# Fused P/Q/U projection into one PSUM product with one Vector evacuation, and a single software pipeline for the second half of each layer

A Trainium2 kernel in raw Bass, reviewed for correctness before it was run.

## The reference

~~~python
import numpy as np
import jax
import jax.numpy as jnp
def _softmax(x, axis=-1):
    return jax.nn.softmax(x, axis=axis)
def _gelu(x):
    return jax.nn.gelu(x, approximate=True)
def _silu(x):
    return jax.nn.silu(x)
def _sigmoid(x):
    return jax.nn.sigmoid(x)
def _layernorm(x, axis=-1, eps=1e-05):
    m = jnp.mean(x, axis=axis, keepdims=True)
    v = jnp.var(x, axis=axis, keepdims=True)
    return (x - m) / jnp.sqrt(v + eps)
def _scatter_add(tgt, idx, src, axis=0):
    return tgt.at[idx].add(src)
def _segment_sum(src, seg, n):
    return jax.ops.segment_sum(src, seg, n)
kernel_name = 'mk_gnn_resnorm_d1_gnn_r32_9ddcfd'
def setup_inputs(seed: int=0):
    np.random.seed(seed)
    _w = jnp.asarray
    def _rec_inputs():
        import jax
        import jax.numpy as jnp
        _gk = jax.random.key(seed)
        x = -0.000202 + 1 * jax.random.normal(jax.random.fold_in(_gk, 1), (3125, 128), jnp.float32)
        _s = jax.random.randint(jax.random.fold_in(_gk, 2), (25000,), 0, 3125, jnp.int32)
        _d = jax.random.randint(jax.random.fold_in(_gk, 3), (25000,), 0, 3125, jnp.int32)
        _loop = jnp.arange(3125, dtype=jnp.int32)
        src = jnp.concatenate([_s, _d, _loop])
        dst = jnp.concatenate([_d, _s, _loop])
        _o = jnp.argsort(dst, stable=True)
        src = src[_o]
        dst = dst[_o]
        return (x, src, dst)
    x, src, dst = _rec_inputs()
    def _L0_gnn_setup():
        import jax, jax.numpy as jnp
        import numpy as np
        N_NODES = 50000
        N_EDGES = 12500
        D = 128
        NUM_LAYERS = 3
        DELTA = 4.0
        BN_EPS = 1e-05
        LN_EPS = 1e-05
        STD_EPS = 1e-30
        N_AGG = 4
        N_SCAL = 3
        def _pna_layer(h, src, dst, Mw, Mb, Uw, Ub, bn_g, bn_b, mix_w, mix_b):
            N = h.shape[0]
            msg = jnp.concatenate([h[src], h[dst]], axis=-1) @ Mw.T + Mb
            deg = jax.ops.segment_sum(jnp.ones((msg.shape[0],), msg.dtype), dst, num_segments=N)
            s1 = jax.ops.segment_sum(msg, dst, num_segments=N)
            s2 = jax.ops.segment_sum(msg * msg, dst, num_segments=N)
            mx = jax.ops.segment_max(msg, dst, num_segments=N)
            mn = jax.ops.segment_min(msg, dst, num_segments=N)
            degc = deg[:, None]
            mean = s1 / degc
            var = jax.nn.relu(s2 / degc - mean * mean)
            std = jnp.sqrt(var + STD_EPS)
            agg = jnp.concatenate([mx, mn, std, var], axis=-1)
            logd = jnp.log(deg + 1.0)[:, None]
            h_neigh = jnp.concatenate([agg, agg * (logd / DELTA), agg * (DELTA / logd)], axis=-1)
            u = jnp.concatenate([h, h_neigh], axis=-1) @ Uw.T + Ub
            u = u * jnp.sqrt(1.0 / N)
            mu = jnp.mean(u, axis=0)
            v = jnp.mean((u - mu) ** 2, axis=0)
            u = (u - mu) / jnp.sqrt(v + BN_EPS) * bn_g + bn_b
            out = jax.nn.leaky_relu(u @ mix_w.T + mix_b, 0.01)
            return out + h
        key = jax.random.key(seed)
        ks = jax.random.split(key, 8)
        L = NUM_LAYERS
        s = 0.05
        feat = jax.random.normal(ks[0], (N_NODES, D), jnp.float32)
        src = jax.random.randint(ks[1], (N_EDGES,), 0, N_NODES, dtype=jnp.int32)
        dst = jax.random.randint(ks[2], (N_EDGES,), 0, N_NODES, dtype=jnp.int32)
        u_in = (N_AGG * N_SCAL + 1) * D
        Mw = jax.random.normal(ks[3], (L, D, 2 * D), jnp.float32) * s
        Mb = jnp.zeros((L, D), jnp.float32)
        Uw = jax.random.normal(ks[4], (L, D, u_in), jnp.float32) * s
        Ub = jnp.zeros((L, D), jnp.float32)
        bn_g = jnp.ones((L, D), jnp.float32)
        bn_b = jnp.zeros((L, D), jnp.float32)
        mix_w = jax.random.normal(ks[5], (L, D, D), jnp.float32) * s
        mix_b = jnp.zeros((L, D), jnp.float32)
        ln_g = jnp.ones((L, D), jnp.float32)
        ln_b = jnp.zeros((L, D), jnp.float32)
        return dict(feat=feat, src=src, dst=dst, Mw=Mw, Mb=Mb, Uw=Uw, Ub=Ub, bn_g=bn_g, bn_b=bn_b, mix_w=mix_w, mix_b=mix_b, ln_g=ln_g, ln_b=ln_b)
    _L0_gnn_all = _L0_gnn_setup()
    _L0_gnn_in = {k: v for k, v in _L0_gnn_all.items() if k in ('Mw', 'Mb', 'Uw', 'Ub', 'bn_g', 'bn_b', 'mix_w', 'mix_b', 'ln_g', 'ln_b')}
    del _L0_gnn_all
    return {'x': x, 'src': src, 'dst': dst, 'L0_gnn_Mw': _L0_gnn_in['Mw'], 'L0_gnn_Mb': _L0_gnn_in['Mb'], 'L0_gnn_Uw': _L0_gnn_in['Uw'], 'L0_gnn_Ub': _L0_gnn_in['Ub'], 'L0_gnn_bn_g': _L0_gnn_in['bn_g'], 'L0_gnn_bn_b': _L0_gnn_in['bn_b'], 'L0_gnn_mix_w': _L0_gnn_in['mix_w'], 'L0_gnn_mix_b': _L0_gnn_in['mix_b'], 'L0_gnn_ln_g': _L0_gnn_in['ln_g'], 'L0_gnn_ln_b': _L0_gnn_in['ln_b']}
def reference(x, src, dst, L0_gnn_Mw, L0_gnn_Mb, L0_gnn_Uw, L0_gnn_Ub, L0_gnn_bn_g, L0_gnn_bn_b, L0_gnn_mix_w, L0_gnn_mix_b, L0_gnn_ln_g, L0_gnn_ln_b):
    import jax
    import jax.numpy as jnp
    def _L0_gnn_ref(feat, src, dst, Mw, Mb, Uw, Ub, bn_g, bn_b, mix_w, mix_b, ln_g, ln_b):
        import jax, jax.numpy as jnp
        import numpy as np
        N_NODES = 50000
        N_EDGES = 12500
        D = 128
        NUM_LAYERS = 3
        DELTA = 4.0
        BN_EPS = 1e-05
        LN_EPS = 1e-05
        STD_EPS = 1e-30
        N_AGG = 4
        N_SCAL = 3
        def _pna_layer(h, src, dst, Mw, Mb, Uw, Ub, bn_g, bn_b, mix_w, mix_b):
            N = h.shape[0]
            msg = jnp.concatenate([h[src], h[dst]], axis=-1) @ Mw.T + Mb
            deg = jax.ops.segment_sum(jnp.ones((msg.shape[0],), msg.dtype), dst, num_segments=N)
            s1 = jax.ops.segment_sum(msg, dst, num_segments=N)
            s2 = jax.ops.segment_sum(msg * msg, dst, num_segments=N)
            mx = jax.ops.segment_max(msg, dst, num_segments=N)
            mn = jax.ops.segment_min(msg, dst, num_segments=N)
            degc = deg[:, None]
            mean = s1 / degc
            var = jax.nn.relu(s2 / degc - mean * mean)
            std = jnp.sqrt(var + STD_EPS)
            agg = jnp.concatenate([mx, mn, std, var], axis=-1)
            logd = jnp.log(deg + 1.0)[:, None]
            h_neigh = jnp.concatenate([agg, agg * (logd / DELTA), agg * (DELTA / logd)], axis=-1)
            u = jnp.concatenate([h, h_neigh], axis=-1) @ Uw.T + Ub
            u = u * jnp.sqrt(1.0 / N)
            mu = jnp.mean(u, axis=0)
            v = jnp.mean((u - mu) ** 2, axis=0)
            u = (u - mu) / jnp.sqrt(v + BN_EPS) * bn_g + bn_b
            out = jax.nn.leaky_relu(u @ mix_w.T + mix_b, 0.01)
            return out + h
        N = feat.shape[0]
        loops = jnp.arange(N, dtype=src.dtype)
        src_sl = jnp.concatenate([src, loops])
        dst_sl = jnp.concatenate([dst, loops])
        h = feat
        for l in range(NUM_LAYERS):
            h = _pna_layer(h, src_sl, dst_sl, Mw[l], Mb[l], Uw[l], Ub[l], bn_g[l], bn_b[l], mix_w[l], mix_b[l])
            mu = jnp.mean(h, axis=-1, keepdims=True)
            v = jnp.mean((h - mu) ** 2, axis=-1, keepdims=True)
            h = (h - mu) / jnp.sqrt(v + LN_EPS) * ln_g[l] + ln_b[l]
            h = jax.nn.elu(h)
        return h
    x = _layernorm(x + _L0_gnn_ref(x, src, dst, L0_gnn_Mw, L0_gnn_Mb, L0_gnn_Uw, L0_gnn_Ub, L0_gnn_bn_g, L0_gnn_bn_b, L0_gnn_mix_w, L0_gnn_mix_b, L0_gnn_ln_g, L0_gnn_ln_b), axis=-1)
    return x
_drawn_inputs = setup_inputs
def setup_inputs(seed=0):
    import zlib
    import numpy as np
    out = dict(_drawn_inputs(seed))
    spreads = {'L0_gnn_Mb': (0.0, 0.8),
     'L0_gnn_Ub': (0.0, 0.8),
     'L0_gnn_bn_g': (1.0, 0.2),
     'L0_gnn_bn_b': (0.0, 0.1),
     'L0_gnn_mix_b': (0.0, 0.1),
     'L0_gnn_ln_g': (1.0, 0.2),
     'L0_gnn_ln_b': (0.0, 0.1)}
    factors = {}
    for name, (base, spread) in spreads.items():
        noise = np.random.default_rng([zlib.crc32(name.encode()), seed]).standard_normal(out[name].shape)
        drawn = base * np.exp(spread * noise) if base else spread * noise
        out[name] = jnp.asarray(drawn.astype(out[name].dtype))
    for name, factor in factors.items():
        out[name] = (out[name] * factor).astype(out[name].dtype)
    return out
~~~

## The kernel before

This version passed the check below.

Parts that the change does not touch are left out, as marked.

~~~python
import math
import concourse.bass as bass
from concourse import mybir
from contextlib import ExitStack
FP32 = mybir.dt.float32
BF16 = mybir.dt.bfloat16
I32 = mybir.dt.int32
ALU = mybir.AluOpType
ACT = mybir.ActivationFunctionType
AX = mybir.AxisListType
P = 128
class Signal:
    def __init__(self, sem, per_layer, before=0):
        self.sem, self.per_layer, self.before = sem, per_layer, before
    def at(self, layer, k):
        return layer * self.per_layer + (self.before + k)
class Chain:
    def __init__(self, eng, sem):
        self.eng, self.sem, self.n = eng, sem, 0
    def step(self, ins):
        ins.then_inc(self.sem, 1)
        self.n += 1
# ... lines 23 to 41 left out
def build(nc, x, src, dst, w_pqu, b_qu, w_u, w_mix, v_cols, out):
    N, D = x.shape
    L = w_mix.shape[0]
    E = src.shape[0]
    T = -(-N // P)
    NP = T * P
    LAST = N - (T - 1) * P
    EP, EC = 125, E // 125
    HC = 25
    HCH = EC // HC
    PLAN = slot_plan(N, E, T)
    KW = PLAN[0]
    STRIDE = 8
    WL = KW + STRIDE
    NW = -(-(E // STRIDE + 1) // 16) * 16
    SP_LEN = STRIDE * (NW - 1) + WL
    BINS = 64
    BB = BINS // 4
    GW = 4
    GROUPS = []
# ... lines 62 to 67 left out
    NG = len(GROUPS)
    R = 8
    SQ = 4
# ... lines 71 to 75 left out
    CH = [(c, min(4, T - c)) for c in range(0, T, 4)]
    NC = len(CH)
    INV_N = 1.0 / N
    BN_EPS, LN_EPS, STD_EPS, SLOPE, DELTA = 1e-5, 1e-5, 1e-30, 0.01, 4.0
    ctx = ExitStack()
    with ctx:
        def sb(name, shape, dt=FP32):
            return ctx.enter_context(nc.sbuf_tensor(name, shape, dt))
        def sem(name):
            return ctx.enter_context(nc.semaphore(name))
        src_pad = nc.dram_tensor("src_pad", [SP_LEN], I32).ap()
        windows = nc.dram_tensor("windows", [NW, WL], I32).ap()
        info_dram = nc.dram_tensor("info_by_rank", [NP, 4], I32).ap()
        p_table = nc.dram_tensor("p_table", [NP, D], FP32).ap()
# ... lines 90 to 120 left out
        self_w = sb("self_w", [P, T])
        rdeg = sb("rdeg", [P, T])
        amp = sb("amp", [P, T])
        att = sb("att", [P, T])
        x_r = sb("x_r", [P, T, D])
        hT = sb("hT", [P, NP])
        uT = sb("uT", [P, NP])
        pqu = sb("pqu", [P, T, 3, D])
        w_pqu_sb = sb("w_pqu_sb", [P, 3 * D])
        b_qu_sb = sb("b_qu_sb", [P, 2 * D])
        w_u_sb = sb("w_u_sb", [P, 4, 3 * D])
        w_mix_sb = sb("w_mix_sb", [P, D])
        v_sb = sb("v_sb", [P, 5])
        base = sb("base", [P, 3, T * D])
        flat = base[:, :, :].rearrange("p a f -> p (a f)")
        base_min, base_s1, base_s2 = (base[:, i, :].rearrange("p (t d) -> p t d", d=D) for i in range(3))
        carved = [0]
        def carve(n):
            at = carved[0]
# ... lines 140 to 157 left out
        G = sb("G", [P, R, GW * D])
# ... lines 159 to 176 left out
        ps = ctx.enter_context(nc.psum_tensor("ps", [P, 8, 512], FP32))
# ... lines 178 to 234 left out
        var_ps = Signal(sem("ln_variances"), NC)
        ln_log = Signal(sem("ln_logs"), NC)
        ln_sd = Signal(sem("ln_inverse_deviations"), NC)
        scaled = Signal(sem("ln_scaled"), NC)
        affine = Signal(sem("ln_affine"), NC)
        negpart = Signal(sem("negative_part"), NC)
        expd = Signal(sem("exponential"), NC)
        h_ready = Signal(sem("h_ready"), NC, before=NC)
        pqu_ps = Signal(sem("pqu_products"), T, before=T)
        p_copied = Signal(sem("p_copied"), T, before=T)
        qu_copied = Signal(sem("qu_copied"), T, before=T)
        p_scattered = Signal(sem("p_scattered"), 16 * T, before=16 * T)
        f_turned = sem("final_turned")
        f_added = sem("final_added")
        f_var = sem("final_variance")
        f_sd = sem("final_deviation")
        f_done = sem("final_done")
        f_out = [sem(f"outputs_scattered{i}") for i in range(2)]
        def rows_out(c):
            return 16 * sum(CH[i][1] for i in range(c % 2, c + 1, 2))
        block = ctx.enter_context(nc.Block())
        def hot(t):
            return slice(t * P, (t + 1) * P)
        def cols(c):
            t0, nt = CH[c]
            return slice(t0 * P, (t0 + nt) * P)
        def over_bins(ap):
            return ap.rearrange("p (q f) -> p q f", q=4)
        @block.sync
        def _(sp):
            sp.dma_start(dst_i[:, :], dst.rearrange("(p c) -> p c", p=EP)).then_inc(s_dst, 16)
            sp.wait_ge(s_const, 1)
            sp.dma_start(src_pad[0:E].rearrange("(p c) -> p c", p=EP),
                         src.rearrange("(p c) -> p c", p=EP)).then_inc(s_srcp, 16)
            sp.dma_start(src_pad[E:SP_LEN].rearrange("(a c) -> a c", a=1), zeros_i[:, :]).then_inc(s_srcp, 16)
            sp.dma_start(w_pqu_sb[:, :], w_pqu[0]).then_inc(s_wc, 16)
            sp.dma_start(b_qu_sb[:, :], b_qu[0:1, :].to_broadcast([P, 2 * D])).then_inc(s_wc, 16)
            sp.wait_ge(s_srcp, 32)
            sp.dma_start(windows, bass.AP(tensor=src_pad.tensor, offset=0,
                                          ap=[[STRIDE, NW], [1, WL]])).then_inc(s_win, 16)
            sp.wait_ge(s_infod, 16 * T)
            sp.dma_start(info_r[:, :, :], info_dram.rearrange("(t p) f -> p t f", p=P)).then_inc(s_infor, 16)
            def weights(l, last):
                if isinstance(l, int) and l == 0:
                    pass
                sp.dma_start(w_u_sb[:, :, :], w_u[bass.ds(l, 1)].rearrange("a p k f -> (a p) k f")
                             if not isinstance(l, int) else w_u[l]).then_inc(s_wa, 16)
                sp.dma_start(w_mix_sb[:, :], w_mix[bass.ds(l, 1)].rearrange("a p f -> (a p) f")
                             if not isinstance(l, int) else w_mix[l]).then_inc(s_wa, 16)
                sp.dma_start(v_sb[:, :], v_cols[bass.ds(l, 1)].rearrange("a p f -> (a p) f")
                             if not isinstance(l, int) else v_cols[l]).then_inc(s_wa, 16)
            weights(0, False)
            with sp.Fori(0, L - 1) as l:
                sp.wait_ge(pqu_ps.sem, pqu_ps.at(l, 0))
                sp.wait_ge(qu_copied.sem, qu_copied.at(l, 0))
                sp.dma_start(w_pqu_sb[:, :], w_pqu[bass.ds(l + 1, 1)].rearrange("a p f -> (a p) f")).then_inc(s_wc, 16)
                sp.dma_start(b_qu_sb[:, :], b_qu[bass.ds(l + 1, 1), :].to_broadcast([P, 2 * D])).then_inc(s_wc, 16)
                sp.wait_ge(affine.sem, affine.at(l, NC))
                weights(l + 1, True)
        @block.gpsimd
        def _(pool):
            g = nc.gpsimd
            g.memset(zeros_i[:, :], 0).then_inc(s_const, 1)
            g.iota(digits[:, :, :], [[1, P], [0, HC]], base=0, channel_multiplier=0,
                   allow_small_or_imprecise_dtypes=True).then_inc(s_const, 1)
            g.memset(ones_b[:, :], 1.0)
            g.memset(ones_f[:, :], 1.0)
            g.memset(ones_d[:, :], 1.0 / D)
            g.memset(ident[:, :], 0.0)
            g.memset(eps_ln[:, :], LN_EPS)
            g.memset(eps_std[:, :], STD_EPS)
            g.memset(two_c[:, :], 2.0)
            for t in range(T):
                g.memset(plan_sb[:, t:t + 1], float(PLAN[t]))
            g.memset(x_r[:, T - 1, :], 0.0)
            g.iota(slot_no[:, :, :], [[0, T], [1, KW]], base=0, channel_multiplier=0,
                   allow_small_or_imprecise_dtypes=True)
            g.iota(node_no[:, :], [[P, T]], base=0, channel_multiplier=1).then_inc(s_const, 1)
            pool.wait_ge(s_const, 3)
            g.affine_select(out=ident[:, :], in_=ident[:, :], compare_op=ALU.not_equal, fill=1.0,
                            base=0, pattern=[[-1, P]], channel_multiplier=1)
            g.affine_select(out=before_f[:, :], in_=ones_f[:, :], compare_op=ALU.is_gt, fill=0.0,
                            base=0, pattern=[[1, P]], channel_multiplier=-1)
            g.affine_select(out=before_b[:, :], in_=ones_b[:, :], compare_op=ALU.is_gt, fill=0.0,
                            base=0, pattern=[[1, P]], channel_multiplier=-1).then_inc(s_const, 1)
            pool.wait_ge(s_info, 1)
            for t in range(T):
                g.indirect_dma_start(info_dram, bass.IndirectOffsetOnAxis(ap=rank_i[:, t:t + 1], axis=0),
                                     info[:, t, :], None, bounds_check=NP - 1,
                                     oob_is_err=False).then_inc(s_infod, 16)
            pool.wait_ge(s_rows, 1)
            for t in range(T):
                g.indirect_dma_start(x_r[:, t, :], None, x,
                                     bass.IndirectOffsetOnAxis(ap=node_i[:, t:t + 1], axis=0),
                                     bounds_check=N - 1, oob_is_err=False).then_inc(s_xr, 16)
            pool.wait_ge(s_win, 16)
            for t in range(T):
                g.indirect_dma_start(win_i[:, t, :], None, windows,
                                     bass.IndirectOffsetOnAxis(ap=row_i[:, t:t + 1], axis=0),
                                     bounds_check=NW - 1, oob_is_err=False).then_inc(s_wing, 16)
            def scatter_p(l):
                for t in range(T):
                    pool.wait_ge(p_copied.sem, p_copied.at(l, t + 1))
                    pool.sem_inc(s_turn, 1)
                    g.indirect_dma_start(p_table, bass.IndirectOffsetOnAxis(ap=node_i[:, t:t + 1], axis=0),
                                         pqu[:, t, 0, :], None, bounds_check=NP - 1,
                                         oob_is_err=False).then_inc(p_scattered.sem, 16)
            def extras():
                with pool.If(pool.value_load(extra_i[0:1, T:T + 1], min_val=0, max_val=T * E) > 0):
                    with pool.Fori(0, T) as t:
                        more = pool.value_load(extra_i[0:1, bass.ds(t, 1)], min_val=0, max_val=T * E)
                        with pool.If(more > 0):
                            with pool.Fori(0, more):
                                pool.wait_ge(x_arc, 1)
                                pool.sem_clear(x_arc)
                                g.indirect_dma_start(ex_src[:, :], None,
                                                     src_pad.rearrange("(e a) -> e a", a=1),
                                                     bass.IndirectOffsetOnAxis(ap=ex_arc[:, :], axis=0))\
                                    .then_inc(x_src, 16)
                                pool.wait_ge(x_node, 1)
                                pool.sem_clear(x_node)
                                g.indirect_dma_start(ex_p[:, 0, :], None, p_table,
                                                     bass.IndirectOffsetOnAxis(ap=ex_node[:, :], axis=0))\
# ... lines 358 to 361 left out
            def gather(l):
                pool.wait_ge(p_scattered.sem, p_scattered.at(l, 0))
                pool.sem_inc(s_turn, 1)
                extras()
                for n, (t, _, k0, nk) in enumerate(GROUPS):
                    if n >= R:
                        pool.wait_ge(dve_used.sem, dve_used.at(l, n - R + 1))
                        pool.wait_ge(pe_used.sem, pe_used.at(l, n - R + 1))
                        pool.sem_inc(s_turn, 1)
                    for j in range(nk):
# ... lines 372 to 374 left out
            scatter_p(-1)
            pool.wait_ge(s_idx, 1)
            pool.wait_ge(s_extra, 1)
            with pool.Fori(0, L - 1) as l:
                gather(l)
                scatter_p(l)
            gather(L - 1)
            for t in range(T):
                pool.wait_ge(f_done, t + 1)
                g.indirect_dma_start(out, bass.IndirectOffsetOnAxis(ap=node_i[:, t:t + 1], axis=0),
                                     o_sb[:, (t // 4) % 2, (t % 4) * D:(t % 4 + 1) * D], None,
                                     bounds_check=N - 1, oob_is_err=False).then_inc(f_out[(t // 4) % 2], 16)
            for c in (NC - 2, NC - 1):
                pool.wait_ge(f_out[c % 2], rows_out(c))
        @block.tensor
        def _(pe):
# ... lines 391 to 397 left out
            pe.wait_ge(s_digits, 1)
            count(0, True, False).then_inc(s_hist, 1)
            with pe.Fori(0, (HCH - 1) // 2 - 1) as i:
                pe.wait_ge(s_digits, 2 * i + 2)
                count(1, False, False).then_inc(s_hist, 1)
                pe.wait_ge(s_digits, 2 * i + 3)
                count(0, False, False).then_inc(s_hist, 1)
            pe.wait_ge(s_digits, HCH - 1)
            count(1, False, False).then_inc(s_hist, 1)
            pe.wait_ge(s_digits, HCH)
            count(0, False, True).then_inc(s_hist, 1)
            pe.wait_ge(s_const, 4)
            pe.wait_ge(s_deg, 1)
            mm(ps[:, 1, 0:T], before_f[:, :], deg[:, :], start=True, stop=True)
            mm(ps[:, 1, 32:32 + T], ones_f[:, :], deg[:, :], start=True, stop=True).then_inc(s_pre, 1)
            pe.wait_ge(s_bins, 1)
            hb = hot_bin[:, :, :].rearrange("p (q b) t -> p q (b t)", q=4)
            for q in range(4):
                mm(ps[:, q, 0:BB * T], before_b[:, :], hb[:, q, :], start=True, stop=True)
                ins = mm(ps[:, 4 + q, 0:BB * T], ones_b[:, :], hb[:, q, :], start=True, stop=True)
            ins.then_inc(s_places, 1)
            for c, (t0, nt) in enumerate(CH):
                if c == 0:
                    pe.wait_ge(s_xr, 16 * T)
                if c >= 2:
                    pe.wait_ge(h_ready.sem, c - 1)
                for i in range(nt):
                    ins = nc.tensor.transpose(ps[:, c % 2, i * D:(i + 1) * D], x_r[:, t0 + i, :], ident[:, :])
                ins.then_inc(s_xT, 1)
            def project(l, t):
                if t == 0:
                    pe.wait_ge(s_wc, 32 * (l + 2))
                if t % 4 == 0:
                    pe.wait_ge(h_ready.sem, h_ready.at(l, t // 4 + 1))
                if t >= 2:
                    pe.wait_ge(p_copied.sem, p_copied.at(l, t - 1))
                    pe.wait_ge(qu_copied.sem, qu_copied.at(l, t - 1))
                mm(ps[:, 4 + t % 2, 0:D], hT[:, hot(t)], w_pqu_sb[:, 0:D], start=True, stop=True)
                mm(ps[:, 6 + t % 2, 0:2 * D], hT[:, hot(t)], w_pqu_sb[:, D:3 * D],
                   start=True, stop=True).then_inc(pqu_ps.sem, 1)
            for t in range(T):
                project(-1, t)
            pe.wait_ge(s_idx, 1)
            nc.tensor.transpose(ps[0:T, 4, 0:P], small[:, 3, :], ident[:, :]).then_inc(s_gT, 1)
            pe.wait_ge(s_most, 1)
            nc.tensor.transpose(ps[0:1, 5, 0:T], extra_t[:, :], ident[0:T, 0:T]).then_inc(s_mostT, 1)
            def stage_a(l):
                for s in range(T + 3):
                    if s < T:
                        for n in tile_groups[s]:
                            _, j, _, nk = GROUPS[n]
                            w = nk * D
                            last = n == tile_groups[s][-1]
                            if j == 0 and s >= 2:
                                pe.wait_ge(sums_read.sem, sums_read.at(l, s - 1))
                            pe.wait_ge(gathered[n % R].sem, gathered[n % R].at(l, slot_before[n]))
                            mm(ps[:, s % 2, 0:w], ident[:, :], G[:, n % R, 0:w], start=j == 0, stop=last)
                            pe.wait_ge(squared.sem, squared.at(l, n + 1))
                            mm(ps[:, 2 + s % 2, 0:w], ident[:, :], sq[:, n % SQ, 0:w], start=j == 0,
# ... lines 457 to 467 left out
                    if 0 <= t < T:
# ... lines 469 to 473 left out
                        for i in range(4):
                            ins = mm(ps[:, 6, 0:3 * D], aggT[:, t % 2, i * D:(i + 1) * D], w_u_sb[:, i, :],
                                     start=i == 0, stop=i == 3)
                        ins.then_inc(z_done.sem, 1)
                    t = s - 3
                    if 0 <= t < T:
                        pe.wait_ge(u_ready.sem, u_ready.at(l, t + 1))
                        if t >= 1:
                            pe.wait_ge(u_copied.sem, u_copied.at(l, t))
                        nc.tensor.transpose(ps[:, 7, 0:D], u_sb[:, t % 2, :], ident[:, :])\
                            .then_inc(u_turned.sem, 1)
            def stage_b(l):
                for s in range(NC + 2):
                    c = s
                    if c < NC:
                        w = CH[c][1] * D
                        pe.wait_ge(uhat.sem, uhat.at(l, c + 1))
                        if c >= 2:
                            pe.wait_ge(biased.sem, biased.at(l, c - 1))
                        mm(ps[:, c % 2, 0:w], w_mix_sb[:, :], uT[:, cols(c)], start=True,
                           stop=True).then_inc(mixed.sem, 1)
                    c = s - 1
                    if 0 <= c < NC:
                        w = CH[c][1] * D
                        pe.wait_ge(resid.sem, resid.at(l, c + 1))
                        if c >= 2:
                            pe.wait_ge(centred.sem, centred.at(l, c - 1))
                        mm(ps[:, 2 + c % 2, 0:w], ones_d[:, :], hT[:, cols(c)], start=True,
                           stop=True).then_inc(mean_ps.sem, 1)
                    c = s - 2
                    if 0 <= c < NC:
                        w = CH[c][1] * D
                        pe.wait_ge(csq.sem, csq.at(l, c + 1))
                        if c >= 2:
                            pe.wait_ge(ln_sd.sem, ln_sd.at(l, c - 1))
                        mm(ps[:, 4 + c % 2, 0:w], ones_d[:, :], cb[:, 1, c % 2, 0:w], start=True,
                           stop=True).then_inc(var_ps.sem, 1)
            with pe.Fori(0, L - 1) as l:
                stage_a(l)
                stage_b(l)
                for t in range(T):
                    project(l, t)
            stage_a(L - 1)
            stage_b(L - 1)
            for c, (t0, nt) in enumerate(CH):
                pe.wait_ge(h_ready.sem, h_ready.at(L - 1, c + 1))
                if c >= 2:
                    pe.wait_ge(f_added, c - 1)
                for i in range(nt):
                    ins = nc.tensor.transpose(ps[:, 6 + c % 2, i * D:(i + 1) * D], hT[:, hot(t0 + i)], ident[:, :])
                ins.then_inc(f_turned, 1)
        @block.scalar
        def _(act):
            f = nc.scalar.activation
            for c in range(NC):
                act.wait_ge(s_xT, c + 1)
                f(hT[:, cols(c)], ps[:, c % 2, 0:CH[c][1] * D], ACT.Copy).then_inc(h_ready.sem, 1)
            def project(l, t):
                act.wait_ge(pqu_ps.sem, pqu_ps.at(l, t + 1))
                f(pqu[:, t, 0, :], ps[:, 4 + t % 2, 0:D], ACT.Copy).then_inc(p_copied.sem, 1)
            for t in range(T):
                project(-1, t)
            act.wait_ge(s_rows, 2)
            act.wait_ge(s_const, 3)
            f(amp[:, :], deg_r[:, :], ACT.Ln, bias=two_c[:, 0:1]).then_inc(s_lnd, 1)
            def stage_a(l):
                for s in range(T + 3):
                    if s < T:
                        for n in tile_groups[s]:
                            w = GROUPS[n][3] * D
                            act.wait_ge(gathered[n % R].sem, gathered[n % R].at(l, slot_before[n]))
                            if n >= SQ:
                                act.wait_ge(pe_used.sem, pe_used.at(l, n - SQ + 1))
                            f(sq[:, n % SQ, 0:w], G[:, n % R, 0:w], ACT.Square).then_inc(squared.sem, 1)
                        act.wait_ge(var_ready.sem, var_ready.at(l, s + 1))
                        f(agg[:, s % 2, 2 * D:3 * D], agg[:, s % 2, 3 * D:4 * D], ACT.Sqrt,
                          bias=eps_std[:, 0:1]).then_inc(std_ready.sem, 1)
                    t = s - 1
                    if 0 <= t < T:
                        act.wait_ge(agg_turned.sem, agg_turned.at(l, t + 1))
                        if t >= 2:
                            act.wait_ge(z_done.sem, z_done.at(l, t - 1))
                        f(aggT[:, t % 2, :], ps[:, 4 + t % 2, :], ACT.Copy).then_inc(agg_copied.sem, 1)
                    t = s - 3
                    if 0 <= t < T:
                        act.wait_ge(u_turned.sem, u_turned.at(l, t + 1))
                        f(uT[:, hot(t)], ps[:, 7, 0:D], ACT.Copy).then_inc(u_copied.sem, 1)
                act.wait_ge(bn_var.sem, bn_var.at(l, 1))
                f(mv[:, 3:4], mv[:, 2:3], ACT.Sqrt).then_inc(bn_sd.sem, 1)
            def stage_b(l, next_layer):
                act.wait_ge(bn_ready.sem, bn_ready.at(l, 1))
                for s in range(NC + 2):
                    c = s
                    if c < NC:
                        w = CH[c][1] * D
                        f(uT[:, cols(c)], uT[:, cols(c)], ACT.Identity, scale=mv[:, 4:5],
                          bias=mv[:, 6:7]).then_inc(uhat.sem, 1)
                        act.wait_ge(mixed.sem, mixed.at(l, c + 1))
                        if c >= 2:
                            act.wait_ge(resid.sem, resid.at(l, c - 1))
                        f(cb[:, 0, c % 2, 0:w], ps[:, c % 2, 0:w], ACT.Identity,
                          bias=v_sb[:, 2:3]).then_inc(biased.sem, 1)
                    c = s - 1
                    if 0 <= c < NC:
                        w = CH[c][1] * D
                        act.wait_ge(centred.sem, centred.at(l, c + 1))
                        if c >= 2:
                            act.wait_ge(scaled.sem, scaled.at(l, c - 1))
                        f(cb[:, 1, c % 2, 0:w], hT[:, cols(c)], ACT.Square).then_inc(csq.sem, 1)
                    c = s - 2
                    if 0 <= c < NC:
                        w = CH[c][1] * D
                        act.wait_ge(var_ps.sem, var_ps.at(l, c + 1))
                        f(cb[:, 1, c % 2, 0:w], ps[:, 4 + c % 2, 0:w], ACT.Ln,
                          bias=eps_ln[:, 0:1]).then_inc(ln_log.sem, 1)
                        act.wait_ge(ln_log.sem, ln_log.at(l, c + 1))
                        f(cb[:, 1, c % 2, 0:w], cb[:, 1, c % 2, 0:w], ACT.Exp,
                          scale=-0.5).then_inc(ln_sd.sem, 1)
                for s in range(NC + 2):
                    c = s
                    if c < NC:
                        act.wait_ge(scaled.sem, scaled.at(l, c + 1))
                        f(hT[:, cols(c)], hT[:, cols(c)], ACT.Identity, scale=v_sb[:, 3:4],
                          bias=v_sb[:, 4:5]).then_inc(affine.sem, 1)
                    c = s - 1
                    if 0 <= c < NC:
                        w = CH[c][1] * D
                        act.wait_ge(negpart.sem, negpart.at(l, c + 1))
                        f(cb[:, 0, c % 2, 0:w], cb[:, 0, c % 2, 0:w], ACT.Exp).then_inc(expd.sem, 1)
                    c = s - 2
                    if next_layer and 0 <= c < NC:
                        for t in range(CH[c][0], CH[c][0] + CH[c][1]):
                            project(l, t)
            with act.Fori(0, L - 1) as l:
                stage_a(l)
                stage_b(l, True)
            stage_a(L - 1)
            stage_b(L - 1, False)
            for c, (t0, nt) in enumerate(CH):
                act.wait_ge(f_var, c + 1)
                f(fsd[:, c % 2, 0:nt], fmv[:, c % 2, 0:nt, 1], ACT.Sqrt, bias=eps_ln[:, 0:1]).then_inc(f_sd, 1)
        @block.vector
        def _(dve):
            v = nc.vector
            ch = Chain(dve, s_dch)
            TT, TS, STT = v.tensor_tensor, v.tensor_scalar, v.scalar_tensor_tensor
            dve.wait_ge(s_dst, 16)
            ch.step(TS(digit_i[:, 0, :], dst_i[:, :], P - 1, None, ALU.bitwise_and))
            ch.step(TS(digit_i[:, 1, :], dst_i[:, :], 7, None, ALU.logical_shift_right))
            ch.wait()
            ch.step(v.tensor_copy(digit_b[:, :, :], digit_i[:, :, :]))
            ch.wait()
            dve.wait_ge(s_const, 3)
            def hots(b, at):
                lo = digit_b[:, 0:1, bass.ds(at, HC)]
                hi = digit_b[:, 1:2, bass.ds(at, HC)]
                TT(hot_lo[:, b, :, :], digits[0:EP, :, :], lo.to_broadcast([EP, P, HC]), ALU.is_equal)
                TT(hot_hi[:, b, :, :], digits[0:EP, 0:T, :], hi.to_broadcast([EP, T, HC]),
# ... lines 632 to 683 left out
            ch.wait()
            TS(row_i[:, :], info_r[:, :, 0], 3, None, ALU.logical_shift_right).then_inc(s_rows, 1)
            v.tensor_copy(node_f[:, :], info_r[:, :, 2])
            v.tensor_copy(start_r[:, :], info_r[:, :, 0])
            v.tensor_copy(deg_r[:, :], info_r[:, :, 1]).then_inc(s_rows, 1)
            dve.wait_ge(s_rows, 2)
            for i in range(3):
                TS(bits_i[:, i, :], info_r[:, :, 0], 2 - i, 1, ALU.logical_shift_right, ALU.bitwise_and)
            ch.step(TS(small[:, 0, :], deg_r[:, :], 1.0, None, ALU.add))
            ch.wait()
            ch.step(v.tensor_copy(bits_f[:, :, :], bits_i[:, :, :]))
            ch.step(v.reciprocal(rdeg[:, :], small[:, 0, :]))
            def project(l, t):
                if t == 0:
                    dve.wait_ge(s_wc, 32 * (l + 2))
                dve.wait_ge(pqu_ps.sem, pqu_ps.at(l, t + 1))
                TT(pqu[:, t, 1:3, :].rearrange("p a d -> p (a d)"), ps[:, 6 + t % 2, 0:2 * D], b_qu_sb[:, :],
                   ALU.add).then_inc(qu_copied.sem, 1)
            for t in range(T):
                project(-1, t)
            dve.wait_ge(s_lnd, 1)
            ch.step(TS(amp[:, :], amp[:, :], 1.0 / DELTA, None, ALU.mult))
            ch.wait()
            ch.step(v.reciprocal(att[:, :], amp[:, :]))
            dve.wait_ge(s_wing, 16 * T)
            def win(b, w, o=0):
                return win_f[:, b, :].rearrange("p (t k) -> p t k", k=WL)[:, :, o:o + w]
            def per_node(ap, w):
                return ap.rearrange("p (t a) -> p t a", a=1).to_broadcast([P, T, w])
            ch.step(v.tensor_copy(win(0, WL), win_i[:, :, :]))
            w = WL
# ... lines 715 to 745 left out
            dve.wait_ge(s_gT, 1)
            v.tensor_reduce(extra_t[:, :], ps[0:T, 4, 0:P], AX.X, ALU.max).then_inc(s_most, 1)
            dve.wait_ge(s_mostT, 1)
            ch.step(v.memset(small[0:1, 1, :], 1.0))
# ... lines 750 to 762 left out
            def groups(l, t):
                own = tile_groups[t]
                rest = GROUPS[own[1]][3] < GW
                for n in own:
# ... lines 767 to 785 left out
                    TT(acc[:, 0, :], acc[:, 0, :], here, ALU.max)
                    TT(acc[:, 1, :], acc[:, 1, :], here, ALU.min).then_inc(dve_used.sem, 1)
            def open_bases():
                own = pqu[:, :, 0, :]
# ... lines 790 to 842 left out
            def finals(l, t):
                A = agg[:, t % 2, :]
# ... lines 845 to 870 left out
                ch.wait()
                TS(A[:, 3 * D:4 * D], tmp[:, 3, :], 0.0, None, ALU.max).then_inc(var_ready.sem, 1)
            def combine(l, t):
                U = u_sb[:, t % 2, :]
# ... lines 875 to 880 left out
                ch.wait()
                STT(U, ps[:, 6, 2 * D:3 * D], att[:, t:t + 1], U, ALU.mult, ALU.add).then_inc(u_ready.sem, 1)
            def stage_a(l):
                dve.wait_ge(p_scattered.sem, p_scattered.at(l, 0))
# ... lines 885 to 899 left out
                ch.wait()
                TS(mv[:, 2:3], mv[:, 1:2], INV_N, BN_EPS, ALU.mult, ALU.add).then_inc(bn_var.sem, 1)
                dve.wait_ge(s_wa, 48 * (l + 1))
                dve.wait_ge(bn_sd.sem, bn_sd.at(l, 1))
                ch.step(v.reciprocal(mv[:, 5:6], mv[:, 3:4]))
                ch.wait()
                ch.step(STT(mv[:, 4:5], mv[:, 5:6], math.sqrt(INV_N), v_sb[:, 0:1], ALU.mult, ALU.mult))
                ch.wait()
                ch.step(TT(mv[:, 7:8], mv[:, 0:1], mv[:, 4:5], ALU.mult))
                ch.wait()
                TT(mv[:, 6:7], v_sb[:, 1:2], mv[:, 7:8], ALU.subtract).then_inc(bn_ready.sem, 1)
            def stage_b(l, next_layer):
                for s in range(NC + 2):
                    c = s
                    if c < NC:
                        w = CH[c][1] * D
                        t_c = cb[:, 0, c % 2, 0:w]
                        dve.wait_ge(biased.sem, biased.at(l, c + 1))
                        ch.step(STT(t_c, t_c, SLOPE, t_c, ALU.mult, ALU.max))
                        ch.wait()
                        TT(hT[:, cols(c)], hT[:, cols(c)], t_c, ALU.add).then_inc(resid.sem, 1)
                    c = s - 1
                    if 0 <= c < NC:
                        w = CH[c][1] * D
                        dve.wait_ge(mean_ps.sem, mean_ps.at(l, c + 1))
                        TT(hT[:, cols(c)], hT[:, cols(c)], ps[:, 2 + c % 2, 0:w], ALU.subtract)\
                            .then_inc(centred.sem, 1)
                    c = s - 2
                    if 0 <= c < NC:
                        w = CH[c][1] * D
                        sd = cb[:, 1, c % 2, 0:w]
                        dve.wait_ge(ln_sd.sem, ln_sd.at(l, c + 1))
                        TT(hT[:, cols(c)], hT[:, cols(c)], sd, ALU.mult).then_inc(scaled.sem, 1)
                for s in range(NC + 2):
                    c = s
                    if c < NC:
                        w = CH[c][1] * D
                        dve.wait_ge(affine.sem, affine.at(l, c + 1))
                        TS(cb[:, 0, c % 2, 0:w], hT[:, cols(c)], 0.0, None, ALU.min).then_inc(negpart.sem, 1)
                    c = s - 1
                    if 0 <= c < NC:
                        w = CH[c][1] * D
                        dve.wait_ge(expd.sem, expd.at(l, c + 1))
                        ch.step(STT(hT[:, cols(c)], hT[:, cols(c)], 0.0, cb[:, 0, c % 2, 0:w], ALU.max, ALU.add))
                        ch.wait()
                        TS(hT[:, cols(c)], hT[:, cols(c)], -1.0, None, ALU.add).then_inc(h_ready.sem, 1)
                    c = s - 2
                    if next_layer and 0 <= c < NC:
                        for t in range(CH[c][0], CH[c][0] + CH[c][1]):
                            project(l, t)
            with dve.Fori(0, L - 1) as l:
                stage_a(l)
                stage_b(l, True)
                ch.restart()
            stage_a(L - 1)
            stage_b(L - 1, False)
            for c, (t0, nt) in enumerate(CH):
                w = nt * D
                dve.wait_ge(f_turned, c + 1)
                TT(y_sb[:, c % 2, 0:w], ps[:, 6 + c % 2, 0:w],
                   x_r[:, t0:t0 + nt, :].rearrange("p t d -> p (t d)"), ALU.add).then_inc(f_added, 1)
                dve.wait_ge(f_added, c + 1)
                for i in range(nt):
                    ch.step(v.bn_stats(fstats[:, i, :], y_sb[:, c % 2, i * D:(i + 1) * D]))
                ch.wait()
                for i in range(nt):
# ... lines 966 to 976 left out
def kernel(x, src, dst, L0_gnn_Mw, L0_gnn_Mb, L0_gnn_Uw, L0_gnn_Ub, L0_gnn_bn_g, L0_gnn_bn_b,
# ... lines 978 to 982 left out
    L, D = Mw.shape[0], Mw.shape[1]
# ... lines 984 to 992 left out
    args = [nc.dram_tensor(f"in_{k}", a.shape, mybir.dt.from_np(a.dtype), kind="ExternalInput").ap()
            for k, a in arrays.items()]
    out = nc.dram_tensor("out_h", arrays["x"].shape, FP32, kind="ExternalOutput").ap()
# ... lines 996 to 999 left out
~~~

## The change

The three projections of a node tile become one 384-column matmul in banks 6 and 7. The Vector engine evacuates it with one add against a bias row whose first 128 entries are zero, so one signal, `pqu_copied`, replaces `p_copied` and `qu_copied`. The two passes of `stage_b` (layer norm, then affine, ELU and projection) become one pipeline of `NC + 5` steps, with ELU's negative part moved to `y_sb` so that it no longer shares `cb`. ScalarE loads the table set holding both Ln and Exp once per `stage_b`.

~~~diff
--- before.py
+++ after.py
@@ -126,9 +126,9 @@
         hT = sb("hT", [P, NP])
         uT = sb("uT", [P, NP])
         pqu = sb("pqu", [P, T, 3, D])
         w_pqu_sb = sb("w_pqu_sb", [P, 3 * D])
-        b_qu_sb = sb("b_qu_sb", [P, 2 * D])
+        b_pqu_sb = sb("b_pqu_sb", [P, 3 * D])
         w_u_sb = sb("w_u_sb", [P, 4, 3 * D])
         w_mix_sb = sb("w_mix_sb", [P, D])
         v_sb = sb("v_sb", [P, 5])
         base = sb("base", [P, 3, T * D])
@@ -240,10 +240,9 @@
         negpart = Signal(sem("negative_part"), NC)
         expd = Signal(sem("exponential"), NC)
         h_ready = Signal(sem("h_ready"), NC, before=NC)
         pqu_ps = Signal(sem("pqu_products"), T, before=T)
-        p_copied = Signal(sem("p_copied"), T, before=T)
-        qu_copied = Signal(sem("qu_copied"), T, before=T)
+        pqu_copied = Signal(sem("pqu_copied"), T, before=T)
         p_scattered = Signal(sem("p_scattered"), 16 * T, before=16 * T)
         f_turned = sem("final_turned")
         f_added = sem("final_added")
         f_var = sem("final_variance")
@@ -267,9 +266,9 @@
             sp.dma_start(src_pad[0:E].rearrange("(p c) -> p c", p=EP),
                          src.rearrange("(p c) -> p c", p=EP)).then_inc(s_srcp, 16)
             sp.dma_start(src_pad[E:SP_LEN].rearrange("(a c) -> a c", a=1), zeros_i[:, :]).then_inc(s_srcp, 16)
             sp.dma_start(w_pqu_sb[:, :], w_pqu[0]).then_inc(s_wc, 16)
-            sp.dma_start(b_qu_sb[:, :], b_qu[0:1, :].to_broadcast([P, 2 * D])).then_inc(s_wc, 16)
+            sp.dma_start(b_pqu_sb[:, D:3 * D], b_qu[0:1, :].to_broadcast([P, 2 * D])).then_inc(s_wc, 16)
             sp.wait_ge(s_srcp, 32)
             sp.dma_start(windows, bass.AP(tensor=src_pad.tensor, offset=0,
                                           ap=[[STRIDE, NW], [1, WL]])).then_inc(s_win, 16)
             sp.wait_ge(s_infod, 16 * T)
@@ -285,11 +284,10 @@
                              if not isinstance(l, int) else v_cols[l]).then_inc(s_wa, 16)
             weights(0, False)
             with sp.Fori(0, L - 1) as l:
                 sp.wait_ge(pqu_ps.sem, pqu_ps.at(l, 0))
-                sp.wait_ge(qu_copied.sem, qu_copied.at(l, 0))
                 sp.dma_start(w_pqu_sb[:, :], w_pqu[bass.ds(l + 1, 1)].rearrange("a p f -> (a p) f")).then_inc(s_wc, 16)
-                sp.dma_start(b_qu_sb[:, :], b_qu[bass.ds(l + 1, 1), :].to_broadcast([P, 2 * D])).then_inc(s_wc, 16)
+                sp.dma_start(b_pqu_sb[:, D:3 * D], b_qu[bass.ds(l + 1, 1), :].to_broadcast([P, 2 * D])).then_inc(s_wc, 16)
                 sp.wait_ge(affine.sem, affine.at(l, NC))
                 weights(l + 1, True)
         @block.gpsimd
         def _(pool):
@@ -303,8 +301,9 @@
             g.memset(ident[:, :], 0.0)
             g.memset(eps_ln[:, :], LN_EPS)
             g.memset(eps_std[:, :], STD_EPS)
             g.memset(two_c[:, :], 2.0)
+            g.memset(b_pqu_sb[:, 0:D], 0.0)
             for t in range(T):
                 g.memset(plan_sb[:, t:t + 1], float(PLAN[t]))
             g.memset(x_r[:, T - 1, :], 0.0)
             g.iota(slot_no[:, :, :], [[0, T], [1, KW]], base=0, channel_multiplier=0,
@@ -333,9 +332,9 @@
                                      bass.IndirectOffsetOnAxis(ap=row_i[:, t:t + 1], axis=0),
                                      bounds_check=NW - 1, oob_is_err=False).then_inc(s_wing, 16)
             def scatter_p(l):
                 for t in range(T):
-                    pool.wait_ge(p_copied.sem, p_copied.at(l, t + 1))
+                    pool.wait_ge(pqu_copied.sem, pqu_copied.at(l, t + 1))
                     pool.sem_inc(s_turn, 1)
                     g.indirect_dma_start(p_table, bass.IndirectOffsetOnAxis(ap=node_i[:, t:t + 1], axis=0),
                                          pqu[:, t, 0, :], None, bounds_check=NP - 1,
                                          oob_is_err=False).then_inc(p_scattered.sem, 16)
@@ -429,12 +428,10 @@
                     pe.wait_ge(s_wc, 32 * (l + 2))
                 if t % 4 == 0:
                     pe.wait_ge(h_ready.sem, h_ready.at(l, t // 4 + 1))
                 if t >= 2:
-                    pe.wait_ge(p_copied.sem, p_copied.at(l, t - 1))
-                    pe.wait_ge(qu_copied.sem, qu_copied.at(l, t - 1))
-                mm(ps[:, 4 + t % 2, 0:D], hT[:, hot(t)], w_pqu_sb[:, 0:D], start=True, stop=True)
-                mm(ps[:, 6 + t % 2, 0:2 * D], hT[:, hot(t)], w_pqu_sb[:, D:3 * D],
+                    pe.wait_ge(pqu_copied.sem, pqu_copied.at(l, t - 1))
+                mm(ps[:, 6 + t % 2, 0:3 * D], hT[:, hot(t)], w_pqu_sb[:, :],
                    start=True, stop=True).then_inc(pqu_ps.sem, 1)
             for t in range(T):
                 project(-1, t)
             pe.wait_ge(s_idx, 1)
@@ -481,10 +478,10 @@
                         if t >= 1:
                             pe.wait_ge(u_copied.sem, u_copied.at(l, t))
                         nc.tensor.transpose(ps[:, 7, 0:D], u_sb[:, t % 2, :], ident[:, :])\
                             .then_inc(u_turned.sem, 1)
-            def stage_b(l):
-                for s in range(NC + 2):
+            def stage_b(l, next_layer):
+                for s in range(NC + 5):
                     c = s
                     if c < NC:
                         w = CH[c][1] * D
                         pe.wait_ge(uhat.sem, uhat.at(l, c + 1))
@@ -507,15 +504,17 @@
                         if c >= 2:
                             pe.wait_ge(ln_sd.sem, ln_sd.at(l, c - 1))
                         mm(ps[:, 4 + c % 2, 0:w], ones_d[:, :], cb[:, 1, c % 2, 0:w], start=True,
                            stop=True).then_inc(var_ps.sem, 1)
+                    c = s - 5
+                    if next_layer and 0 <= c < NC:
+                        for t in range(CH[c][0], CH[c][0] + CH[c][1]):
+                            project(l, t)
             with pe.Fori(0, L - 1) as l:
                 stage_a(l)
-                stage_b(l)
-                for t in range(T):
-                    project(l, t)
+                stage_b(l, True)
             stage_a(L - 1)
-            stage_b(L - 1)
+            stage_b(L - 1, False)
             for c, (t0, nt) in enumerate(CH):
                 pe.wait_ge(h_ready.sem, h_ready.at(L - 1, c + 1))
                 if c >= 2:
                     pe.wait_ge(f_added, c - 1)
@@ -527,13 +526,8 @@
             f = nc.scalar.activation
             for c in range(NC):
                 act.wait_ge(s_xT, c + 1)
                 f(hT[:, cols(c)], ps[:, c % 2, 0:CH[c][1] * D], ACT.Copy).then_inc(h_ready.sem, 1)
-            def project(l, t):
-                act.wait_ge(pqu_ps.sem, pqu_ps.at(l, t + 1))
-                f(pqu[:, t, 0, :], ps[:, 4 + t % 2, 0:D], ACT.Copy).then_inc(p_copied.sem, 1)
-            for t in range(T):
-                project(-1, t)
             act.wait_ge(s_rows, 2)
             act.wait_ge(s_const, 3)
             f(amp[:, :], deg_r[:, :], ACT.Ln, bias=two_c[:, 0:1]).then_inc(s_lnd, 1)
             def stage_a(l):
@@ -559,11 +553,12 @@
                         act.wait_ge(u_turned.sem, u_turned.at(l, t + 1))
                         f(uT[:, hot(t)], ps[:, 7, 0:D], ACT.Copy).then_inc(u_copied.sem, 1)
                 act.wait_ge(bn_var.sem, bn_var.at(l, 1))
                 f(mv[:, 3:4], mv[:, 2:3], ACT.Sqrt).then_inc(bn_sd.sem, 1)
-            def stage_b(l, next_layer):
+            def stage_b(l):
+                nc.scalar.preload_act_table_set("natural_log_exp_and_others")
                 act.wait_ge(bn_ready.sem, bn_ready.at(l, 1))
-                for s in range(NC + 2):
+                for s in range(NC + 5):
                     c = s
                     if c < NC:
                         w = CH[c][1] * D
                         f(uT[:, cols(c)], uT[:, cols(c)], ACT.Identity, scale=mv[:, 4:5],
@@ -588,28 +583,23 @@
                           bias=eps_ln[:, 0:1]).then_inc(ln_log.sem, 1)
                         act.wait_ge(ln_log.sem, ln_log.at(l, c + 1))
                         f(cb[:, 1, c % 2, 0:w], cb[:, 1, c % 2, 0:w], ACT.Exp,
                           scale=-0.5).then_inc(ln_sd.sem, 1)
-                for s in range(NC + 2):
-                    c = s
-                    if c < NC:
+                    c = s - 3
+                    if 0 <= c < NC:
                         act.wait_ge(scaled.sem, scaled.at(l, c + 1))
                         f(hT[:, cols(c)], hT[:, cols(c)], ACT.Identity, scale=v_sb[:, 3:4],
                           bias=v_sb[:, 4:5]).then_inc(affine.sem, 1)
-                    c = s - 1
+                    c = s - 4
                     if 0 <= c < NC:
                         w = CH[c][1] * D
                         act.wait_ge(negpart.sem, negpart.at(l, c + 1))
-                        f(cb[:, 0, c % 2, 0:w], cb[:, 0, c % 2, 0:w], ACT.Exp).then_inc(expd.sem, 1)
-                    c = s - 2
-                    if next_layer and 0 <= c < NC:
-                        for t in range(CH[c][0], CH[c][0] + CH[c][1]):
-                            project(l, t)
+                        f(y_sb[:, c % 2, 0:w], y_sb[:, c % 2, 0:w], ACT.Exp).then_inc(expd.sem, 1)
             with act.Fori(0, L - 1) as l:
                 stage_a(l)
-                stage_b(l, True)
+                stage_b(l)
             stage_a(L - 1)
-            stage_b(L - 1, False)
+            stage_b(L - 1)
             for c, (t0, nt) in enumerate(CH):
                 act.wait_ge(f_var, c + 1)
                 f(fsd[:, c % 2, 0:nt], fmv[:, c % 2, 0:nt, 1], ACT.Sqrt, bias=eps_ln[:, 0:1]).then_inc(f_sd, 1)
         @block.vector
@@ -696,10 +686,10 @@
             def project(l, t):
                 if t == 0:
                     dve.wait_ge(s_wc, 32 * (l + 2))
                 dve.wait_ge(pqu_ps.sem, pqu_ps.at(l, t + 1))
-                TT(pqu[:, t, 1:3, :].rearrange("p a d -> p (a d)"), ps[:, 6 + t % 2, 0:2 * D], b_qu_sb[:, :],
-                   ALU.add).then_inc(qu_copied.sem, 1)
+                TT(pqu[:, t, :, :].rearrange("p a d -> p (a d)"), ps[:, 6 + t % 2, 0:3 * D], b_pqu_sb[:, :],
+                   ALU.add).then_inc(pqu_copied.sem, 1)
             for t in range(T):
                 project(-1, t)
             dve.wait_ge(s_lnd, 1)
             ch.step(TS(amp[:, :], amp[:, :], 1.0 / DELTA, None, ALU.mult))
@@ -908,9 +898,9 @@
                 ch.step(TT(mv[:, 7:8], mv[:, 0:1], mv[:, 4:5], ALU.mult))
                 ch.wait()
                 TT(mv[:, 6:7], v_sb[:, 1:2], mv[:, 7:8], ALU.subtract).then_inc(bn_ready.sem, 1)
             def stage_b(l, next_layer):
-                for s in range(NC + 2):
+                for s in range(NC + 5):
                     c = s
                     if c < NC:
                         w = CH[c][1] * D
                         t_c = cb[:, 0, c % 2, 0:w]
@@ -929,22 +919,21 @@
                         w = CH[c][1] * D
                         sd = cb[:, 1, c % 2, 0:w]
                         dve.wait_ge(ln_sd.sem, ln_sd.at(l, c + 1))
                         TT(hT[:, cols(c)], hT[:, cols(c)], sd, ALU.mult).then_inc(scaled.sem, 1)
-                for s in range(NC + 2):
-                    c = s
-                    if c < NC:
+                    c = s - 3
+                    if 0 <= c < NC:
                         w = CH[c][1] * D
                         dve.wait_ge(affine.sem, affine.at(l, c + 1))
-                        TS(cb[:, 0, c % 2, 0:w], hT[:, cols(c)], 0.0, None, ALU.min).then_inc(negpart.sem, 1)
-                    c = s - 1
+                        TS(y_sb[:, c % 2, 0:w], hT[:, cols(c)], 0.0, None, ALU.min).then_inc(negpart.sem, 1)
+                    c = s - 4
                     if 0 <= c < NC:
                         w = CH[c][1] * D
                         dve.wait_ge(expd.sem, expd.at(l, c + 1))
-                        ch.step(STT(hT[:, cols(c)], hT[:, cols(c)], 0.0, cb[:, 0, c % 2, 0:w], ALU.max, ALU.add))
+                        ch.step(STT(hT[:, cols(c)], hT[:, cols(c)], 0.0, y_sb[:, c % 2, 0:w], ALU.max, ALU.add))
                         ch.wait()
                         TS(hT[:, cols(c)], hT[:, cols(c)], -1.0, None, ALU.add).then_inc(h_ready.sem, 1)
-                    c = s - 2
+                    c = s - 5
                     if next_layer and 0 <= c < NC:
                         for t in range(CH[c][0], CH[c][0] + CH[c][1]):
                             project(l, t)
             with dve.Fori(0, L - 1) as l:
~~~

## The check

The check is the build for the chip, then a run in the instruction-level simulator with its race detector on. The run must end, and the outputs must be finite and agree with the reference within bounds. The ways it can end:

A. it passes
B. a data race: two accesses to the same memory (SBUF, PSUM or DRAM) that nothing orders, a PSUM bank conflict among them
C. a semaphore race: a wait that different increments can meet, or an increment or clear that is not ordered with a wait and can change what the wait sees
D. deadlock or hang: instructions wait on each other for ever, whether the build finds the cycle, the simulator stops, or the run times out
E. NaN or inf turns up in an output or on the way
F. wrong values: finite, but they differ from the reference by more than the check allows
G. a read of memory that was never written or still holds another tile's data, or an access out of bounds
H. the build refuses the kernel: no space, an operand or instruction that the hardware rules do not allow, or a check of the builder such as low-precision accumulation
I. the chip stops the program with an error

## The review, before the run

Sizes: N=3125, T=25, NC=7 (six chunks of four tiles, one of one), L=3.

**Bias reload against the bias readers (least trusted).** `b_pqu_sb[:, D:3 * D]` is written by a DMA from the sync queue. DVE reads it in `project`: `TT(pqu[:, t, :, :]..., ps[:, 6 + t % 2, 0:3 * D], b_pqu_sb[:, :], ALU.add)`.

- The RAW side is held by `dve.wait_ge(s_wc, 32 * (l + 2))`.
- For the WAR side, the old loop waited on both `pqu_ps.at(l, 0)` and `qu_copied.at(l, 0)` before it reloaded weights and bias. The new loop keeps only `sp.wait_ge(pqu_ps.sem, pqu_ps.at(l, 0))`.
- In trip l=0 that wait is for 25. PE posts the 25th increment when the matmul of tile 24 completes, and DVE itself waits for that increment before it reads the bias for tile 24.
- PE's project of t=24 waited for `pqu_copied.at(l, 23)`, so tiles 0 to 22 are known to be evacuated. The reads for tiles 23 and 24 are ordered with nothing on the sync queue.
- Nothing earlier on that queue helps. `weights(0, False)` has no wait, and in trip 1 `affine.at(0, NC)` precedes the projections concerned. Trip 1 therefore has the same hole at count 50.
- `w_pqu_sb` is safe, because PE is its only reader and `pqu_ps` is PE's completion.

Timing probably hides this from the values. Two DVE adds of 384 columns take about 1 µs, while the Trainium skill's "DMA: Bandwidth & Descriptors" gives about 2 µs of fixed cost per DMA, and the weight DMA is issued first. A detector that works on ordering reports it all the same.

**Zero third of the bias.** The Pool memset precedes the `node_no` iota that posts the third `s_const` increment, and DVE waits for `s_const` 3 long before `project`. The DMA covers only columns D to 3D, so the bytes are disjoint.

**PSUM.** 384 fp32 columns fit one bank. `project` uses banks 6 and 7, while `stage_b` uses 0–1, 2–3 and 4–5, so the interleave shares no bank. Reuse at t≥2 waits for `pqu_copied.at(l, t - 1)`, which covers tile t-2. Before `project`, DVE's and ACT's reads of banks 6 and 7 from `stage_a` precede `h_ready`. Afterwards, the next `stage_a` waits for gathers that follow every scatter, hence every `pqu_copied`.

**Deadlock.** At step s, PE does mix(s), mean(s-1), var(s-2), project(s-5). ACT does uhat/bias(s), square(s-1), Ln/Exp(s-2), affine(s-3), exp(s-4). DVE does resid(s), centre(s-1), scale(s-2), min(s-3), ELU(s-4), project(s-5). Each wait points to an earlier step, or to work that its producer places before any return wait. Of the work in the same step, PE's project(s-5) blocks only on DVE's project, and everything DVE needs from PE has already been issued.

**Buffers.** `cb[:, 0]` reuse waits for `resid` of c-2, and `cb[:, 1]` for `scaled` of c-2. DVE rewrites `y_sb[:, c % 2]` one step after its own read for c-2, which was closed by `ch.wait()`. ACT's Exp waits for `negpart`. The declaration of `y_sb` is not shown; an alias of `base` or `G` would be dead in `stage_b`.

**Pool.** `scatter_p` waits for `pqu_copied.at(l, t + 1)`, which covers the P third. DVE's rewrite of `pqu` follows the `p_scattered` wait in `stage_a`.

**Next weights.** `affine.at(l, NC)` still follows the last readers of `v_sb`, `w_mix_sb` and `w_u_sb`.

**Semaphore counts.** `pqu_copied` gains 25 per layer from one engine. `s_wc` increments for l+1 start only after both waiters have passed the earlier value, since DVE must have evacuated tile 22.

**Numerics.** P plus zero is unchanged. Ln and Exp share the set named, as the skill's "ScalarE: Activation LUTs" page lists. The SBUF growth is 512 bytes per partition.

Chances: A 8%, B 84%, C 2%, D 2%, E 0.5%, F 1%, G 0.5%, H 1.5%, I 0.5%.

Forecast: B

## The result

The version failed with a data race.

~~~text
RaceCondition: Single-core race (core 0)
WRITE(b_pqu_sb) without proper synchronization with prior op READ(b_pqu_sb) which is DVE instruction #95, but this WRITE is only synchronized with DVE instructions through #93. The current op is SDMA packets on HWDGE queue of SP (qSPDynamicHW) engines 0,1,2,3,4,5,6,7,8,9,10,11,12,13,14,15 (#11 on engine 0).
Prior Instruction I-8853 : DVE TensorTensor wait:S[pqu_products]>=25 out=[dt.float32@pqu_set+9216:[[9600, 128], [1, 384]]] in=[dt.float32@ps_set+3072:[[4096, 128], [1, 384]], dt.float32@b_pqu_sb_set:[[384, 128], [1, 384]]] op=AluOpType.add  update:S[pqu_copied]++1
Current Instruction I-86 :  SP DMACopy out=[dt.float32@b_pqu_sb_set+128:[[384, 128], [1, 256]], R64[SP_bcreg0_lo:SP_bcreg0_hi]] in=[dt.float32@in_b_qu_set:R[SP_tmp_84][[0, 128], [1, 256]], R64[SP_bcreg0_lo:SP_bcreg0_hi]] queue=qSPDynamicHW mode=Copy oob_is_err=True cce_op=AluOpType.bypass single_packet=False ant_dge_precooked=True  update:S[pqu_weights_loaded]+=16
~~~

## The repair

A later version passed the same check. Against the failing version:

~~~diff
--- before.py
+++ after.py
@@ -278,19 +278,19 @@
                     pass
                 sp.dma_start(w_u_sb[:, :, :], w_u[bass.ds(l, 1)].rearrange("a p k f -> (a p) k f")
                              if not isinstance(l, int) else w_u[l]).then_inc(s_wa, 16)
                 sp.dma_start(w_mix_sb[:, :], w_mix[bass.ds(l, 1)].rearrange("a p f -> (a p) f")
                              if not isinstance(l, int) else w_mix[l]).then_inc(s_wa, 16)
                 sp.dma_start(v_sb[:, :], v_cols[bass.ds(l, 1)].rearrange("a p f -> (a p) f")
                              if not isinstance(l, int) else v_cols[l]).then_inc(s_wa, 16)
             weights(0, False)
             with sp.Fori(0, L - 1) as l:
-                sp.wait_ge(pqu_ps.sem, pqu_ps.at(l, 0))
+                sp.wait_ge(pqu_copied.sem, pqu_copied.at(l, 0))
                 sp.dma_start(w_pqu_sb[:, :], w_pqu[bass.ds(l + 1, 1)].rearrange("a p f -> (a p) f")).then_inc(s_wc, 16)
                 sp.dma_start(b_pqu_sb[:, D:3 * D], b_qu[bass.ds(l + 1, 1), :].to_broadcast([P, 2 * D])).then_inc(s_wc, 16)
                 sp.wait_ge(affine.sem, affine.at(l, NC))
                 weights(l + 1, True)
         @block.gpsimd
         def _(pool):
             g = nc.gpsimd
             g.memset(zeros_i[:, :], 0).then_inc(s_const, 1)
             g.iota(digits[:, :, :], [[1, P], [0, HC]], base=0, channel_multiplier=0,
~~~

## Why

**Cause.** `b_pqu_sb` is written by the sync queue and read only by DVE:

- The writer is `sp.dma_start(b_pqu_sb[:, D:3 * D], b_qu[bass.ds(l + 1, 1), :]...)` in the sync loop.
- The reader is the add in DVE's `project`, which ends in `.then_inc(pqu_copied.sem, 1)`.

The change deleted `sp.wait_ge(qu_copied.sem, qu_copied.at(l, 0))`. It left `sp.wait_ge(pqu_ps.sem, pqu_ps.at(l, 0))` as the only guard before both reloads. `pqu_ps` is PE's signal. It says the matmul has read its weights, not that DVE has read the bias.

**Arithmetic.** `at` returns `layer * per_layer + (before + k)`, with both constants equal to T = 25.

- In trip l=0, `pqu_ps.at(0, 0)` is 25. The 25th increment comes from `project(-1, 24)` on PE.
- DVE's add for tile 24 waits for `pqu_ps.at(-1, 25)`, which is also 25. One increment releases both the bias reload and the last read of the old bias.
- Before its tile 24 matmul, PE passed `pqu_copied.at(-1, 23)`, which is 23. The sync queue therefore inherits order with the adds of tiles 0 to 22 only.

**Match with the message.**

- The prior instruction waits for `S[pqu_products]>=25` and writes `pqu_set+9216`. A tile takes 384 elements, so 9216 / 384 = 24. It reads `ps_set+3072`, which is bank 6 (6 × 512), as `6 + t % 2` gives for tile 24.
- "Only synchronized with DVE instructions through #93" fits tile 22 being #93, tile 23 being #94 and tile 24 being #95. By this count the read for tile 23 is unordered too, although the message names only #95.
- The write is to `b_pqu_sb_set+128` with 256 columns, which is the `D:3 * D` reload. The reader's value 25 belongs to `project(-1, 24)`, whose bias the reload of trip 0 overwrites.

**Repair.** The one changed line waits for `pqu_copied.at(l, 0)` instead, which is 25 in trip 0 and 50 in trip 1. The 25th `pqu_copied` increment is posted when DVE's add for tile 24 completes, so every read of the old bias precedes the reload.

Dropping the `pqu_ps` wait costs nothing. Each of those adds waited for its own matmul, so PE's reads of `w_pqu_sb` are also finished. This is a cure: it puts a real completion edge from the reader to the writer.

The wait cannot block on the DMA it guards. The adds it counts in trip 0 need only the first two `s_wc` increments, and those are issued before the loop.

**Lines not involved.** The merged matmul, the zeroed first third of the bias, the `y_sb` move, the table-set preload and the `NC + 5` pipeline all stay as they were in the version that passed.

**Not settled.** The report stops at the first race. That trip 1 had the same hole at count 50 follows from the code but was not reported. Whether any value would have been wrong is not shown.

## On a chip

It could do harm: DVE's adds for tiles 23 and 24 could take the next layer's bias for their Q and U columns, and the result would be finite but wrong. The window is open by the code, since nothing there orders write after read. How often it would be hit is not shown, but the Trainium skill's "DMA: Bandwidth & Descriptors" gives a hardware-generated DMA a first byte at about 0.6 µs, while two 384-column adds from PSUM take about 1 µs, so timing gives no safe margin.

## The review in hindsight

The review was right on letter and place. The deciding step was to give each reloaded buffer its own reader: PE for `w_pqu_sb` and DVE for the bias. It then asked what the remaining wait proves about DVE. The line "The reads for tiles 23 and 24 are ordered with nothing on the sync queue" agrees with the tool's "through #93" and #95.

One step is weaker than it looks. "Timing probably hides this from the values" sets about 1 µs of adds against "about 2 µs of fixed cost per DMA". Most of that fixed cost is the receipt after the last byte has landed. The moment that matters for overwriting the bias is when bytes start to arrive, which can be well before 2 µs. Issuing the weight DMA first does not close the gap either, since DMAs on one queue may overlap. The forecast did not rest on this step.

The other sections, on PSUM banks, pipeline order and `y_sb`, are supported by the repaired version, which passed with those lines unchanged.

## What to carry to other kernels

When signals are merged or a wait is dropped, list every buffer that the wait guarded and name every engine that reads each one; the wait before a refill must imply the completion of each of those reads. A producer's signal that also releases the reader proves nothing about the reader being done. With double buffering, the producer's own back-pressure covers the reader only up to two tiles ago, so work out the last tiles with numbers. Waiting on the end of the chain, here the evacuation, can cover the earlier readers as well.
